# A change to a kernel

A Trainium2 kernel in raw Bass. Each change is traced through the code before it is run; then its result is given, and at the end why.

## The inputs

From the reference program:

~~~python
kernel_name = 'mk_gnn_resnorm_d1_gnn_r8_07de26'
~~~

The reference program's inputs, by name, type and shape:

~~~text
x: float32 [12500, 64]
src: int32 [400000]
dst: int32 [400000]
L0_gnn_w_lin: float32 [64, 64]
L0_gnn_b_lin: float32 [64]
L0_gnn_enc_in_w: float32 [64, 192]
L0_gnn_enc_in_b: float32 [192]
L0_gnn_enc_out_w: float32 [64, 64]
L0_gnn_enc_out_b: float32 [64]
L0_gnn_enc_ff_w: float32 [64, 64]
L0_gnn_enc_ff_b: float32 [64]
L0_gnn_pma_lin_w: float32 [64, 64]
L0_gnn_pma_lin_b: float32 [64]
L0_gnn_pma_seed: float32 [1, 64]
L0_gnn_pma_in_w: float32 [64, 192]
L0_gnn_pma_in_b: float32 [192]
L0_gnn_pma_out_w: float32 [64, 64]
L0_gnn_pma_out_b: float32 [64]
L0_gnn_pma_ff_w: float32 [64, 64]
L0_gnn_pma_ff_b: float32 [64]
L0_gnn_dec_in_w: float32 [64, 192]
L0_gnn_dec_in_b: float32 [192]
L0_gnn_dec_out_w: float32 [64, 64]
L0_gnn_dec_out_b: float32 [64]
L0_gnn_dec_ff_w: float32 [64, 64]
L0_gnn_dec_ff_b: float32 [64]
~~~

## The kernel

This version passes the check below. Parts that the changes do not touch are left out, as marked.

~~~python
from contextlib import ExitStack
import concourse.bass as bass
from concourse import mybir
ALU = mybir.AluOpType
ACT = mybir.ActivationFunctionType
F32 = mybir.dt.float32
I32 = mybir.dt.int32
BF16 = mybir.dt.bfloat16
U8 = mybir.dt.uint8
AX_X = mybir.AxisListType.X
P = 128
D = 64
DEG = 32
QUADS = P // DEG
OCT = 8
PAIRS = OCT // 2
OCTS_PER_IT = P // (QUADS * OCT)
RING = 8
MASKED = -3.0e38
FLT_MAX = 3.4028234663852886e38
EPS = 1e-5
SAMPLES = 1250
SAMPLE_TILES = 25
ROW = 3 * D
CHUNK = 4
STAGED = 16
DIRECT = 4
FILLED = 4
DIRECT_BUFFER = (0, 1, 2, 3)
PERIOD = 16
L_SCORES = 1
L_SOFTMAX = 2
L_NORM = 3
L_ATTEND = 4
L_H2 = 4
L_FF = 4
L_PMA = 4
L_BACK = 5
L_MASK2 = 8
L_SEED = 8
L_SEED_T = 9
L_WEIGHTS = 10
L_POOL = 11
L_DEC1 = 12
L_DEC2 = 13
L_OUT = 14
L_Y = 15
AT_SEARCH = -6
AT_STRETCH = -8
AT_SHIFT = -4
AT_ROWS = -15
AT_ACT_ROWS = -21
ACT_FIRST = 2 * PERIOD // 4
ACT_STEPS = range(-19, -6)
class Step:
    def __init__(self, group, at, octets):
        self.group, self.at, self.looped, self.octets = group, at, not isinstance(group, int), octets
    def octet(self, lag):
        n = self.group * PERIOD + (self.at - lag)
        return n if self.looped else min(n, self.octets)
    def batch(self, lag):
        return self.group * (PERIOD // 2) + (self.at - lag) // 2
    def iteration(self, lag):
        return self.group * (PERIOD // 4) + (self.at - lag) // 4
    def round(self, lag):
        return self.group * (PERIOD // RING) + (self.at - lag) // RING
    def period(self, lag):
        return self.group + (self.at - lag) // PERIOD
    def slot(self, lag, n):
        return (self.at - lag) % n
    def has(self, lag):
        return self.looped or 0 <= self.at - lag < self.octets
    def has_batch(self, lag):
        return (self.at - lag) % 2 == 0 and (self.looped or 0 <= self.at - lag < self.octets)
    def has_iteration(self, lag):
        return (self.at - lag) % 4 == 0 and (self.looped or 0 <= self.at - lag < self.octets)
def wait(eng, sem, count):
    if isinstance(count, int) and count <= 0:
        return
    eng.wait_ge(sem, count)
def wait_apart(eng, sem, count, passed):
    if isinstance(count, int) and count <= 0:
        return
    eng.wait_ge(sem, count)
    if not isinstance(count, int):
        eng.sem_inc(passed, 1)
def gnn_kernel(nc, a, out):
    x, src, dst = a["x"], a["src"], a["dst"]
    w = {k[len("L0_gnn_"):]: v for k, v in a.items() if k.startswith("L0_gnn_")}
    N, E = x.shape[0], src.shape[0]
    ITS = -(-N // P)
    NPAD = ITS * P
    LAST = N - (ITS - 1) * P
    FULL = ITS - 1
    CHUNKS = -(-ITS // CHUNK)
    FILLS = 2 * FILLED
    OCTETS = -(-N // (QUADS * OCT))
    STRIDE = E // SAMPLES
    WIN = STRIDE + DEG
    WIN_BYTES = 2 * WIN * 4
    assert x.shape[1] == D and SAMPLES * STRIDE == E and STRIDE % DEG == 0 and WIN < 512 and ITS % 2 == 0
    SAMPLE_ROWS = SAMPLES // SAMPLE_TILES
    assert (SAMPLES - 1) // 16 * 16 == SAMPLES - 2 and ITS - (CHUNKS - 1) * CHUNK == 2 and CHUNKS > STAGED
    assert STAGED * CHUNK * ROW == RING * OCT * ROW
    BITS = 9
    SHIFTS = 6
    FILL_AFTER = (24, 24, 24, 24, 24)
    ITEMS = [item for c in range(CHUNKS)
             for item in [("chunk", c)] + [("fill", f) for f, at in enumerate(FILL_AFTER) if at == c]]
    AHEAD = len(ITEMS)
    ITEMS += [("fill", f) for f in range(len(FILL_AFTER), FILLS)]
    def pairs_in(i):
        kind, n = ITEMS[i]
        return (min((n + 1) * CHUNK, ITS) - n * CHUNK) // 2 if kind == "chunk" else CHUNK // 2
    def place_of(i):
        kind, n = ITEMS[i]
        return n if kind == "fill" or n < STAGED else STAGED // 2 + (n - STAGED) % (STAGED // 2)
    def kept_from(i):
        kind, n = ITEMS[i]
        return n if kind == "fill" else n - STAGED // 2 if n >= STAGED else None
    def tiles_of(octet):
        if not isinstance(octet, int):
            return OCT
        return min(max(-(-N // QUADS) - octet * OCT, 0), OCT)
    LOOP_FROM = L_Y + 1
    GROUPS = (OCTETS - LOOP_FROM) // PERIOD - 1
    LOOP_TO = LOOP_FROM + PERIOD * GROUPS
    END = OCTETS + L_Y
    EARLY = (LOOP_TO - 1 - L_Y) // OCTS_PER_IT + 1
    NORM_PARTS = 7
    PARTS = [(EARLY * i // NORM_PARTS, EARLY * (i + 1) // NORM_PARTS) for i in range(NORM_PARTS)] + [(EARLY, ITS)]
    assert LOOP_TO + 1 + 2 * NORM_PARTS < END
    with ExitStack() as ctx:
        def sb(name, shape, dt=F32):
            return ctx.enter_context(nc.sbuf_tensor(name, shape, dt))
        def sem(name):
            return ctx.enter_context(nc.semaphore(name))
        win_table = nc.dram_tensor("win_table", (SAMPLES, 2 * WIN), I32).ap()
        win_bytes = win_table.rearrange("r n -> (r n)").unsqueeze(0).bitcast(U8)
        table = nc.dram_tensor("node_table", (N, ROW), F32).ap()
        gathered = sb("gathered", [P, RING, OCT * ROW])
# ... lines 142 to 156 left out
        count_turned = sb("count_turned", [P, DEG])
        count_slot = sb("count_slot", [P, ITS * DEG])
        rows = sb("rows", [P, ITS, D])
        count_seed = sb("count_seed", [P, ITS, QUADS])
        empty2 = sb("empty2", [P, P])
        scores2 = sb("scores2", [P, P])
# ... lines 163 to 173 left out
        decr = sb("decr", [D, P])
        stats = sb("stats", [P, ITS, 6])
        nonempty = sb("nonempty", [P, ITS])
        lnv = sb("lnv", [P, 5, ITS])
        ident = sb("ident", [P, P])
        fold = consts[:, 0:P]
# ... lines 180 to 182 left out
        iota_j = sb("iota_j", [P, DEG])
        node_f = sb("node_f", [P, ITS])
        eps = sb("eps", [P, 1])
        wtab = sb("wtab", [P, ROW])
# ... lines 187 to 196 left out
        wqT2, wkT2_, wvT2, wo2, wkT2, wide, wv23 = (
            borrowed[:, i * D:(i + 2) * D].rearrange("p (a b) -> p a b", a=2) for i in range(10, 24, 2))
        cols = sb("cols", [P, 24])
        COLS = ["b_lin", "ff_b", "pma_b", "seed", "bq2", "bk2", "bv2", "bo2", "bff2", "bv3", "bo3", "bff3",
                "qs", "b1", "b3", "c2", "bv1", "bo1", "bq1", "q_b"]
        col = {n: i for i, n in enumerate(COLS)}
        def c_(n, rows_=D):
            return cols[0:rows_, col[n]:col[n] + 1]
        samples = sb("samples", [P, SAMPLES])
        sample_f = lnv[0:SAMPLE_ROWS, 0, 0:SAMPLE_TILES]
        sample_diag = xp_rows[0:SAMPLE_ROWS, :, :].rearrange("p s n -> p (s n)")[
            :, 24 * D:24 * D + SAMPLES].rearrange("p (k r) -> p k r", k=SAMPLE_TILES)
        ones = pool_part[0:SAMPLE_ROWS, 0:P]
        flags = [sb(f"flags{i}", [P, n], BF16) for i, n in enumerate((SAMPLES, WIN, WIN))]
        odd_turned = sb("odd_turned", [P, 4, DEG], I32)
        win_row = sb("win_row", [P, 4])
        win_idx = sb("win_idx", [P, 4], I32)
        win_first = sb("win_first", [P, DIRECT])
        win_elem = sb("win_elem", [P, DIRECT], I32)
        windows = sb("windows", [P, 4, 2 * WIN + DEG], I32)
        sample_i = windows[0:SAMPLE_ROWS, 2, 0:SAMPLE_TILES]
        node_i = windows[:, 3, 0:ITS]
        iota_ji = windows[:, 3, ITS:ITS + DEG]
        below = sb("below", [P, 1])
        below_i = sb("below_i", [P, 1], I32)
        upto = sb("upto", [P, 1])
        below_bits = sb("below_bits", [P, BITS], I32)
        bit_of = sb("bit_of", [P, BITS], I32)
        count = sb("count", [P, 4, 1])
        count_quad = sb("count_quad", [P, 4, QUADS])
        staged = gathered[:, :, :].rearrange("p s n -> p (s n)").rearrange("p (c n) -> p c n", c=STAGED)
        turned = qT[:, 0:2, 0:2 * P]
        x_slots = hT[:, RING // 2:RING, :].rearrange("p s n -> p (s n)")
        ps = ctx.enter_context(nc.psum_tensor("ps", [P, 8, 512], F32))
        B_Q, B_HX, B_S, B_AV, B_FF, B_POOL, B_SEED = 0, 1, 2, 4, 5, 6, 7
        ps_scores = ps[:, B_S:B_S + 2, :].rearrange("p o n -> p (o n)").rearrange("p (o n) -> p o n", o=2)[:, :, 0:256]
        ps_slots = ps_scores.rearrange("p o (t j) -> p o t j", j=DEG)
        ps_iota = ps[:, B_S, 256:256 + DEG]
        ps_seed = ps[:, B_SEED, 0:P]
        ps_seedT = ps[:, B_POOL, P:2 * P]
        ps_fin = ps[:, B_POOL, 2 * P:3 * P]
        psf = ps[:, :, :].rearrange("p b n -> p (b n)")
        ps_samples = psf[:, 5 * 512:5 * 512 + SAMPLES]
        ps_counts = ps[:, B_S + 1, 256:256 + QUADS + 1]
        w_in = sem("w_in")
        w_first = sem("w_first")
        w_tab = sem("w_tab")
        w_tab_pe = sem("w_tab_pe")
        samples_in = sem("samples_in")
        samples_ps = sem("samples_ps")
        samples_sb = sem("samples_sb")
        table_in = sem("table_in")
        out_done = sem("out_done")
        pool_cst = sem("pool_cst")
        pool_zero = sem("pool_zero")
        dve_zero = sem("dve_zero")
        parts_zero = sem("parts_zero")
        dve_chain = sem("dve_chain")
        prep = sem("prep")
        prep_pe = sem("prep_pe")
        sampled = sem("sampled")
        pieces_ok = sem("pieces_ok")
        win_idx_ready = sem("win_idx_ready")
        win_first_ok = sem("win_first_ok")
        win_elem_ready = sem("win_elem_ready")
        x_turned = sem("x_turned")
        x_copied = sem("x_copied")
        tab_ps = sem("tab_ps")
        tab_even = sem("tab_even")
        tab_odd = sem("tab_odd")
        tab_out = [sem(f"tab_out{i}") for i in range(-(-CHUNKS // 4))]
        x_got = [sem(f"x_got{i}") for i in range(FILLS)]
        samples_read = sem("samples_read")
        x_in = [sem(f"x_in{i}") for i in range(6)]
        win_in = [sem(f"win_in{i}") for i in range(4)]
        odd_in = [[sem(f"odd_in{b}{q}") for q in range(QUADS)] for b in range(3)]
        act_in = [sem(f"act_in{q}") for q in range(QUADS)]
        act_idx_ok = sem("act_idx_ok")
        act_turned_ready = sem("act_turned_ready")
# ... lines 276 to 296 left out
        xp_sb = sem("xp_sb")
        back_ps = sem("back_ps")
        back_sb = sem("back_sb")
        seed_ps = sem("seed_ps")
        mask_ok = sem("mask_ok")
        s_sb = sem("s_sb")
        s_top = sem("s_top")
        s_diff = sem("s_diff")
        p_exp = sem("p_exp")
        p_sum = sem("p_sum")
        p_share = sem("p_share")
        p_norm = sem("p_norm")
        p_diag = sem("p_diag")
        m2_cmp = sem("m2_cmp")
        m2_ok = sem("m2_ok")
        s2_sb = sem("s2_sb")
        s2_top = sem("s2_top")
        s2_diff = sem("s2_diff")
        p2_exp = sem("p2_exp")
        p2_sum = sem("p2_sum")
        p2_share = sem("p2_share")
        p2_norm = sem("p2_norm")
        seedT_ps = sem("seedT_ps")
        weights2_ok = sem("weights2_ok")
        pool_ps = sem("pool_ps")
        pool_own = sem("pool_own")
        pooled_ok = sem("pooled_ok")
        fin_ps = sem("fin_ps")
        pooledT_ok = sem("pooledT_ok")
        hid1_ok = sem("hid1_ok")
        pvec_ok = sem("pvec_ok")
        hid2_ok = sem("hid2_ok")
        dec_ok = sem("dec_ok")
        decr_ok = sem("decr_ok")
        y_ok = sem("y_ok")
        stats_ok = sem("stats_ok")
        ln_ok = sem("ln_ok")
        ln_std = sem("ln_std")
        ln_inv = sem("ln_inv")
        ln_shifted = sem("ln_shifted")
        normed = sem("normed")
        pe_passed, pool_passed, dve_passed = sem("pe_passed"), sem("pool_passed"), sem("dve_passed")
        sp_passed, act_passed = sem("sp_passed"), sem("act_passed")
        block = ctx.enter_context(nc.Block())
        def gathers_of(s, lag, tiles):
            first = 1 if s.slot(lag, RING) < FILLED else 0
            return s.round(lag) * (16 * OCT) + (16 * tiles - 16 * OCT * first)
        def steps(eng, body):
            for t in range(LOOP_FROM):
                body(Step(0, t, OCTETS))
            with eng.Fori(0, GROUPS) as group:
                for k in range(PERIOD):
                    body(Step(group, LOOP_FROM + k, OCTETS))
            for t in range(LOOP_TO, END + 1):
                body(Step(0, t, OCTETS))
        WEIGHT_LOADS = []
        def vec(name, lo=0, hi=D):
            return w[name][lo:hi].rearrange("(n o) -> n o", o=1)
        def load(dst_ap, src_ap):
            WEIGHT_LOADS.append((dst_ap, src_ap))
        FIRST_LOADS = [(wlin[0:D, :], w["w_lin"]), (wraw, w["enc_in_w"]), (mats["enc_out"][:, :], w["enc_out_w"]),
                       (wlin[D:P, :], w["w_lin"])]
        load(p_in[:, :], w["pma_in_w"])
        load(d_in[:, :], w["dec_in_w"])
        load(mats["p_out"][:, :], w["pma_out_w"])
        load(mats["p_ff"][:, :], w["pma_ff_w"])
        load(mats["d_out"][:, :], w["dec_out_w"])
        load(mats["d_ff"][:, :], w["dec_ff_w"])
        load(c_("b_lin"), vec("b_lin"))
        load(cols[D:P, col["b_lin"]:col["b_lin"] + 1], vec("b_lin"))
        load(c_("bq1"), vec("enc_in_b"))
        load(c_("bv1"), vec("enc_in_b", 2 * D, 3 * D))
        load(c_("bo1"), vec("enc_out_b"))
        load(cols[D:P, col["bo1"]:col["bo1"] + 1], vec("enc_out_b"))
        load(c_("ff_b"), vec("enc_ff_b"))
        load(cols[D:P, col["ff_b"]:col["ff_b"] + 1], vec("enc_ff_b"))
        load(c_("pma_b"), vec("pma_lin_b"))
        load(cols[D:P, col["pma_b"]:col["pma_b"] + 1], vec("pma_lin_b"))
        load(c_("seed"), w["pma_seed"].rearrange("o n -> n o"))
# ... lines 376 to 383 left out
        DIAG_LOADS = [(ff_diag[0:D, 0:D], w["enc_ff_w"]), (ff_diag[D:P, D:P], w["enc_ff_w"]),
                      (pma_diag[0:D, 0:D], w["pma_lin_w"]), (pma_diag[D:P, D:P], w["pma_lin_w"])]
        ALL_WEIGHTS = 16 * (len(WEIGHT_LOADS) + len(DIAG_LOADS))
        POOL_CONSTS = 4
        X_PARTS = [(0, 12), (12, 32), (32, 52), (52, 76), (76, FULL)]
        def part_of(m):
            return sum(1 for lo, _ in X_PARTS if lo <= m) - 1 if m < FULL else len(X_PARTS)
        def by_partition(t):
            return t[0:FULL * P].rearrange("(p m) d -> p m d", m=FULL)
        @block.sync
        def _(sp):
            sp.dma_start(sample_i[:, :], dst.rearrange("(p k n) -> p k n", k=SAMPLE_TILES, n=STRIDE)[:, :, 0],
                         allow_slow_non_contiguous=True).then_inc(samples_in, 16)
            sp.wait_ge(dve_zero, 1)
            sp.dma_start(rows[0:LAST, FULL, :], x[N - LAST:N, :]).then_inc(x_in[len(X_PARTS)], 16)
            for i, (lo, hi) in enumerate(X_PARTS):
                sp.dma_start(rows[:, lo:hi, :], by_partition(x)[:, lo:hi, :]).then_inc(x_in[i], 16)
            sp.wait_ge(dve_zero, 2)
            later = WEIGHT_LOADS + DIAG_LOADS
            for i, (kind, c) in enumerate(ITEMS):
                if kind == "fill":
                    continue
                for d_, s_ in later[c:12 * len(later):12] if c < 12 else []:
                    sp.dma_start(d_, s_).then_inc(w_in, 16)
                sp.wait_ge(tab_even, i + 1)
                sp.wait_ge(tab_odd, i + 1)
                chunk = staged[:, place_of(i), :]
                if c < CHUNKS - 1:
                    sp.dma_start(by_partition(table)[:, c * CHUNK:(c + 1) * CHUNK, :],
                                 chunk.rearrange("p (m n) -> p m n", m=CHUNK)).then_inc(tab_out[c // 4], 16)
                else:
                    sp.dma_start(by_partition(table)[:, FULL - 1, :], chunk[:, 0:ROW]).then_inc(tab_out[c // 4], 16)
                    sp.dma_start(table[N - LAST:N, :], chunk[0:LAST, ROW:2 * ROW]).then_inc(tab_out[c // 4], 16)
# ... lines 417 to 424 left out
            def odd_rows(b, count):
                wait_apart(sp, odd_turned_ready, count, sp_passed)
                for q in range(QUADS):
                    _, at = nc.values_load_multi_w_load_instructions(
                        odd_turned[DEG * q:DEG * q + 1, b, :], engines=(mybir.EngineType.SP,), min_val=0,
                        max_val=(SAMPLES - 1) * WIN_BYTES,
                        skip_runtime_bounds_check_because="a count of the samples, less one, in bytes of a row")
                    for j in range(DEG):
                        sp.dma_start(windows[DEG * q + j:DEG * q + j + 1, 1 + b, 0:2 * WIN].bitcast(U8),
                                     win_bytes[:, bass.ds(at[j], WIN_BYTES)]).then_inc(odd_in[b][q], 16)
            sp.wait_ge(table_in, 64)
            with sp.Fori(0, (ITS - 6) // 4) as turn:
                for k in range(3):
                    odd_rows(k, turn * 3 + k + 1)
            odd_rows(0, (ITS - 6) // 4 * 3 + 1)
            stores = 0
            for part, (lo, end) in enumerate(PARTS):
                sp.wait_ge(normed, part + 1)
                hi = min(end, ITS - 1)
                sp.dma_start(by_partition(out)[:, lo:hi, :], rows[:, lo:hi, :]).then_inc(out_done, 16)
                stores += 1
                if end == ITS:
                    sp.dma_start(out[N - LAST:N, :], rows[0:LAST, ITS - 1, :]).then_inc(out_done, 16)
                    stores += 1
            sp.wait_ge(out_done, 16 * stores)
        @block.gpsimd
        def _(pool):
            nc.gpsimd.iota(node_i[:, 0:FULL], [[1, FULL]], 0, QUADS * FULL).then_inc(pool_cst, 1)
            nc.gpsimd.iota(node_i[:, FULL:ITS], [[1, 1]], FULL * P, QUADS).then_inc(pool_cst, 1)
            nc.gpsimd.iota(iota_ji[:, :], [[1, DEG]], 0, 0).then_inc(pool_cst, 1)
            nc.gpsimd.memset(ident[:, :], 0.0).then_inc(pool_zero, 1)
            pool.wait_ge(pool_zero, 1)
            def one_where_zero(view, pattern, base, mult=1):
                nc.gpsimd.affine_select(out=view, in_=view, compare_op=ALU.not_equal, fill=1.0, base=base,
                                        pattern=pattern, channel_multiplier=mult).then_inc(pool_cst, 1)
            one_where_zero(ident[:, :], [[-1, P]], 0)
            def gather_windows(s):
                wait_apart(pool, win_idx_ready, s.period(AT_STRETCH), pool_passed)
                at = s.slot(AT_STRETCH, PERIOD) // OCTS_PER_IT
                pool.indirect_dma_start(
                    out=windows[:, 0, 0:2 * WIN], out_offset=None, in_=win_table,
                    in_offset=bass.IndirectOffsetOnAxis(ap=win_idx[:, at:at + 1], axis=0)).then_inc(win_in[0], 16)
            def gather_direct(u):
                pool.wait_ge(win_elem_ready, u + 1)
                for c, edges in enumerate((dst, src)):
                    pool.indirect_dma_start(
                        out=windows[:, DIRECT_BUFFER[u], c * WIN:(c + 1) * WIN], out_offset=None,
                        in_=edges.rearrange("(n o) -> n o", o=1),
                        in_offset=bass.IndirectOffsetOnAxis(ap=win_elem[:, u:u + 1], axis=0)).then_inc(win_in[DIRECT_BUFFER[u]], 16)
# ... lines 474 to 478 left out
            for t in range(FILLED * OCT):
                pool.indirect_dma_start(
                    out=x_slots[:, t * D:(t + 1) * D], out_offset=None, in_=x,
                    in_offset=bass.IndirectOffsetOnAxis(ap=idx[:, 0, t:t + 1], axis=0)).then_inc(x_got[t // CHUNK], 16)
            for i in range(len(tab_out)):
                stored = 2 if i == len(tab_out) - 1 else 4
                pool.wait_ge(tab_out[i], 16 * stored)
            def step(s):
# ... lines 487 to 498 left out
                if not s.looped and s.at < FILLED:
                    return
                first = s.slot(0, PERIOD) * OCT
                for t in range(tiles_of(s.octet(0))):
                    pool.indirect_dma_start(
                        out=gathered[:, s.slot(0, RING), t * ROW:(t + 1) * ROW], out_offset=None, in_=table,
                        in_offset=bass.IndirectOffsetOnAxis(
                            ap=idx[:, first // DEG, first % DEG + t:first % DEG + t + 1], axis=0),
                    ).then_inc(g_in[s.slot(0, RING)], 16)
            steps(pool, step)
        @block.tensor
        def _(pe):
            flat = sample_diag[:, :, :].rearrange("p k r -> p (k r)")
            def spread(lo, hi):
                pe.matmul(ps_samples[:, lo:hi], ones, flat[:, lo:hi], start=True, stop=True).then_inc(samples_ps, 1)
            def both(t):
                return t.rearrange("p a b -> p (a b)")
# ... lines 516 to 531 left out
            def turn_x(i):
                kind, n = ITEMS[i]
                wait(pe, x_copied, i - 1)
                if kind == "fill":
                    pe.wait_ge(x_got[n], 16 * CHUNK)
                    for k in range(CHUNK // 2):
                        lo = (CHUNK * n + 2 * k) * D
                        mm = pe.transpose(ps[:, i % 2, k * P:(k + 1) * P], x_slots[:, lo:lo + 2 * D], ident[:, :])
                else:
                    last = min((n + 1) * CHUNK, ITS)
                    for part in sorted({part_of(m) for m in range(n * CHUNK, last)}):
                        pe.wait_ge(x_in[part], 16)
                    for k in range((last - n * CHUNK) // 2):
                        m = n * CHUNK + 2 * k
# ... lines 546 to 592 left out
            def turn(s, c, bank):
                for p in range(PAIRS):
                    lo = 2 * p * ROW + c
                    mm = pe.transpose(ps[:, bank, p * P:(p + 1) * P],
                                      gathered[:, s.slot(0, RING), lo:lo + 2 * ROW - 2:3], ident[:, :])
                return mm
# ... lines 599 to 701 left out
            def fin_op(s, lag, ready, out_, lhs, rhs):
                wait_apart(pe, ready, s.iteration(lag) + 1, pe_passed)
                if rhs is ident:
                    mm = pe.transpose(out_, lhs[:, :], rhs[0:lhs.shape[0], 0:lhs.shape[0]])
                else:
                    mm = pe.matmul(out_, lhs[:, :], rhs[:, :], start=True, stop=True)
                mm.then_inc(fin_ps, 1)
            steps(pe, step)
        @block.scalar
        def _(act):
            def copy(o, i):
                return nc.scalar.activation(o, i, ACT.Copy)
            for d_, s_ in FIRST_LOADS:
                act.dma_start(d_, s_).then_inc(w_first, 16)
            def turned_x(i):
                width = P * pairs_in(i)
                act.wait_ge(x_turned, i + 1)
                wait(act, tab_ps, i - 1)
                copy(turned[:, i % 2, 0:width], ps[:, i % 2, 0:width]).then_inc(x_copied, 1)
            def rows_even(lo, hi):
                turned_x(lo)
                for i in range(lo, hi):
                    if i + 1 < hi:
                        turned_x(i + 1)
                    act.wait_ge(tab_ps, i + 1)
                    if kept_from(i) is not None:
                        act.wait_ge(tab_out[kept_from(i) // 4], 16 * 4)
                    copy(staged[:, place_of(i), :].rearrange("p (k h n) -> p k h n", k=2, h=2)[:, 0:pairs_in(i), 0, :],
                         ps[:, 4 + i % 2, 0:pairs_in(i) * ROW].rearrange("p (k n) -> p k n", k=pairs_in(i))
                         ).then_inc(tab_even, 1)
            rows_even(0, AHEAD)
            rows_even(AHEAD, len(ITEMS))
            PLACES = [(r, i) for r in ACT_STEPS for i in range(3)]
            QUAD_PLACES = [9, 10, 10, 10]
            JOBS = [(q, DEG * i // n, DEG * (i + 1) // n) for q, n in enumerate(QUAD_PLACES) for i in range(n)]
# ... lines 737 to 800 left out
            def deviation(lo, hi, n):
                act.wait_ge(ln_ok, 5 * n)
                nc.scalar.activation(lnv[:, 3, lo:hi], lnv[:, 2, lo:hi], ACT.Sqrt, bias=eps[:, 0:1], scale=1.0
                                     ).then_inc(ln_std, 1)
            steps(act, step)
            deviation(EARLY, ITS, 2)
        @block.vector
        def _(dve):
            V = nc.vector
            chained = [0]
            def link(ins):
                chained[0] += 1
                ins.then_inc(dve_chain, 1)
                dve.wait_ge(dve_chain, chained[0])
            V.memset(rows[:, FULL, :], 0.0).then_inc(dve_zero, 1)
            V.memset(ff_diag[:, :], 0.0)
            V.memset(pma_diag[:, :], 0.0).then_inc(dve_zero, 1)
# ... lines 818 to 821 left out
            for lo, hi in ((0, 12), (12, SAMPLE_TILES)):
                V.tensor_tensor(sample_diag[:, lo:hi, :],
                                ident[0:SAMPLE_ROWS, 0:SAMPLE_ROWS].unsqueeze(1).broadcast_to(
                                    (SAMPLE_ROWS, hi - lo, SAMPLE_ROWS)),
                                sample_f[:, lo:hi].unsqueeze(2).broadcast_to((SAMPLE_ROWS, hi - lo, SAMPLE_ROWS)),
                                ALU.mult).then_inc(samples_sb, 1)
            V.memset(consts[:, :], 0.0)
            V.memset(windows[:, :, 2 * WIN:2 * WIN + DEG], 0)
# ... lines 830 to 842 left out
            PIECES = [(0, 512), (512, 1024), (1024, SAMPLES)]
            def count_piece(i):
                lo, hi = PIECES[i]
                lo = max(lo, 1)
                dve.wait_ge(samples_ps, i + 1)
                V.tensor_scalar(flags[0][:, lo:hi], ps_samples[:, lo:hi], node_f[:, 0:1], None, ALU.is_lt, ALU.add,
                                accum_out=win_row[:, i:i + 1]).then_inc(pieces_ok, 1)
            def element_of_row(u):
                dve.wait_ge(win_first_ok, u + 1)
                V.tensor_scalar(win_elem[:, u:u + 1], win_first[:, u:u + 1], float(STRIDE), float(E - WIN), ALU.mult, ALU.min
                                ).then_inc(win_elem_ready, 1)
            def weights_done(ins, n):
                ins.then_inc(w_tab, 1)
                dve.wait_ge(w_tab, n)
# ... lines 857 to 874 left out
            last = V.tensor_copy(samples[:, :], ps_samples)
            last.then_inc(samples_read, 1)
            dve.wait_ge(samples_read, 1)
            link(V.memset(samples[:, 0:1], -1.0))
# ... lines 879 to 888 left out
            def count_rows(u, h, count):
                V.tensor_scalar(flags[0][:, :], samples[:, :], node_f[:, bass.ds(u, 1)], None, ALU.is_lt, ALU.add,
                                accum_out=win_row[:, h:h + 1]).then_inc(sampled, 1)
                dve.wait_ge(sampled, count)
            def rows_of(s):
# ... lines 894 to 899 left out
                else:
# ... lines 901 to 903 left out
                    wait_apart(dve, odd_idx_ok, n, dve_passed)
                    V.transpose(odd_turned[:, at - 1, :], win_idx[:, at:at + 1].broadcast_to((P, DEG))
                                ).then_inc(odd_turned_ready, 1)
            def act_rows_of(s):
                u = s.iteration(AT_ACT_ROWS)
                n = s.period(AT_ACT_ROWS) - 1
                count_rows(u, 0, u - 1)
                V.tensor_scalar(win_idx[:, 0:1], win_row[:, 0:1], -1.0, float(WIN_BYTES), ALU.add, ALU.mult
                                ).then_inc(act_idx_ok, 1)
                wait_apart(dve, act_idx_ok, n, dve_passed)
                V.transpose(odd_turned[:, 3, :], win_idx[:, 0:1].broadcast_to((P, DEG))).then_inc(act_turned_ready, 1)
            def elements_of(u):
                count_rows(u, u % 2, u)
                V.tensor_scalar(win_first[:, u:u + 1], win_row[:, u % 2:u % 2 + 1], -1.0, None, ALU.add
                                ).then_inc(win_first_ok, 1)
                element_of_row(u)
            def direct_landed(u):
                b = DIRECT_BUFFER[u]
                dve.wait_ge(win_in[b], 32 * DIRECT_BUFFER[0:u + 1].count(b))
            def landed(s):
# ... lines 924 to 931 left out
                elif not s.looped and u < ACT_FIRST:
                    dve.wait_ge(win_in[0], 32 + 16)
                else:
                    for q in range(QUADS):
                        dve.wait_ge(act_in[q], s.period(AT_SEARCH) * (16 * DEG) - 16 * DEG)
                return at
            def count_edges(u, h, buffer):
                dst_win = windows[:, buffer, 0:WIN]
                node = node_f[:, bass.ds(u, 1)]
                V.tensor_scalar(flags[1][:, :], dst_win, node, None, ALU.is_lt, ALU.add, accum_out=below[:, :]
                                ).then_inc(found, 1)
                V.tensor_scalar(flags[2][:, :], dst_win, node, None, ALU.is_le, ALU.add, accum_out=upto[:, :]
                                ).then_inc(found, 1)
                dve.wait_ge(found, u * 2 + 2)
                V.tensor_copy(below_i[:, :], below[:, :]).then_inc(found_int, 1)
                V.tensor_scalar(count[:, h, :], upto[:, :], below[:, :], float(DEG), ALU.subtract, ALU.min
                                ).then_inc(found_int, 1)
                dve.wait_ge(found_int, u * 2 + 2)
                V.tensor_tensor(below_bits[:, :], below_i[:, :].broadcast_to((P, BITS)), bit_of[:, :], ALU.bitwise_and
                                ).then_inc(bits_ok, 1)
                V.tensor_scalar(count_quad[:, h, :], quad_of[:, :], count[:, h, :], None, ALU.mult).then_inc(count_ok, 1)
                V.transpose(count_turned[:, :], count[:, h, :].broadcast_to((P, DEG))).then_inc(bits_ok, 1)
                wait_apart(dve, bits_ok, u * 2 + 2, dve_passed)
                V.tensor_copy(count_slot[:, bass.ds(u * DEG, DEG)], count_turned[:, :])
            def shift(u, buffer, bits):
                src_win = windows[:, buffer, WIN:2 * WIN + DEG]
                for b in bits:
                    far = min((1 << b) - 1, WIN - (1 << b)) + DEG
                    V.copy_predicated(src_win[:, 0:far], below_bits[:, b:b + 1].broadcast_to((P, far)),
                                      src_win[:, 1 << b:(1 << b) + far]).then_inc(shifted, 1)
                    wait_apart(dve, shifted, u * BITS + (BITS - b), dve_passed)
            def index_of(buffer, at):
                src_win = windows[:, buffer, WIN:2 * WIN + DEG]
                V.transpose(idx[:, at, :], src_win[:, 0:DEG]).then_inc(idx_ready, 1)
            def search(u):
                direct_landed(u)
                count_edges(u, u, u)
                shift(u, u, range(BITS - 1, -1, -1))
                index_of(u, u)
            def table_odd(i):
                dve.wait_ge(tab_ps, i + 1)
                if kept_from(i) is not None:
                    dve.wait_ge(tab_out[kept_from(i) // 4], 16 * 4)
                V.tensor_copy(staged[:, place_of(i), :].rearrange("p (k h n) -> p k h n", k=2, h=2)[:, 0:pairs_in(i), 1, :],
                              ps[:, 2 + i % 2, 0:pairs_in(i) * ROW].rearrange("p (k n) -> p k n", k=pairs_in(i))
                              ).then_inc(tab_odd, 1)
# ... lines 978 to 995 left out
            def mark(ins):
                marked[0] += 1
                ins.then_inc(prep, 1)
                dve.wait_ge(prep, marked[0])
# ... lines 1000 to 1007 left out
            V.tensor_tensor(c_("bv1"), ps[0:D, 4, 2:3], c_("bv1"), ALU.add)
            link(V.tensor_scalar(c_("qs"), ps[0:D, 4, 0:1], c_("bq2"), D ** -0.5, ALU.add, ALU.mult))
            mark(V.tensor_copy(wide.rearrange("p a b -> p (a b)"), c_("qs").broadcast_to((D, P))))
            dve.wait_ge(prep_pe, 14)
            V.tensor_tensor(c_("bo1", P), c_("b_lin", P), c_("bo1", P), ALU.add).then_inc(dve_chain, 1)
            chained[0] += 1
            V.tensor_scalar(c_("q_b", P), ps[:, 6, D:D + 1], D ** -0.5, None, ALU.mult)
            V.tensor_copy(seed_u[0:D, 6:7], ps[0:D, 6, 3 * D + 1:3 * D + 2])
            V.tensor_copy(seed_u[D:P, 7:8], ps[D:P, 6, 3 * D + 1:3 * D + 2])
# ... lines 1017 to 1030 left out
            def by_slot(ap):
                return ap.rearrange("p (t j) -> p t j", j=DEG)
            iota_slots = iota_j[:, :].unsqueeze(1).broadcast_to((P, 2, DEG))
            searched = [0]
            def step(s):
                if s.has_iteration(L_Y):
                    y_rows(s)
                if s.has_batch(L_SOFTMAX):
                    n = s.batch(L_SOFTMAX)
                    dve.wait_ge(s_ps, n + 1)
                    V.tensor_tensor(
                        empty[:, :].rearrange("p (o t j) -> p o t j", o=2, j=DEG),
                        ps_iota.unsqueeze(1).unsqueeze(1).broadcast_to((P, 2, OCT, DEG)),
                        count_slot[:, bass.ds(n * 16, 16)].rearrange("p (o t) -> p o t", o=2).unsqueeze(3).broadcast_to(
                            (P, 2, OCT, DEG)), ALU.is_ge).then_inc(mask_ok, 1)
                    if s.has_iteration(L_SOFTMAX):
                        m = s.iteration(L_SOFTMAX)
                        V.tensor_copy(count_seed[:, bass.ds(m, 1), :].rearrange("p m a -> p (m a)"), ps_counts[:, 0:QUADS])
                        V.tensor_scalar(nonempty[:, bass.ds(m, 1)], ps_counts[:, QUADS:QUADS + 1], 0.0, None, ALU.is_gt
                                        ).then_inc(counts_read, 1)
                    dve.wait_ge(mask_ok, n + 1)
                    V.scalar_tensor_tensor(ps_scores, empty[:, :].rearrange("p (h n) -> p h n", h=2), MASKED, ps_scores,
                                           ALU.mult, ALU.add).then_inc(s_sb, 1)
                if s.has_batch(L_NORM):
                    pr = probs[:, s.slot(L_NORM, 4) // 2, :]
# ... lines 1056 to 1059 left out
                if s.has_batch(L_NORM):
                    dve.wait_ge(p_sum, n + 1)
                    V.reciprocal(share[:, :], total[:, :]).then_inc(p_share, 1)
                if s.has_batch(L_NORM):
                    dve.wait_ge(p_share, n + 1)
                    V.tensor_tensor(pr.rearrange("p (h t j) -> p h t j", h=2, j=DEG), ps_slots,
                                    share[:, :].rearrange("p (h t) -> p h t", h=2).unsqueeze(3).broadcast_to(
                                        (P, 2, OCT, DEG)), ALU.mult).then_inc(p_norm, 1)
                if s.has(L_H2):
                    wait(dve, av_ps, s.octet(L_H2 - 1))
                    wait(dve, ff_ps, s.octet(L_H2 + 1))
                    V.scalar_tensor_tensor(h2[:, s.slot(L_H2, 2), :], ps[:, B_AV, :], c_("bo1", P),
                                           hT[:, s.slot(L_H2, RING), :], ALU.add, ALU.add).then_inc(h2_sb, 1)
                if s.has_batch(L_SOFTMAX):
                    n = s.batch(L_SOFTMAX)
                    dve.wait_ge(s_sb, n + 1)
                    V.tensor_reduce(top[:, :].rearrange("p (h t) -> p h t", h=2), ps_slots, AX_X, ALU.max
                                    ).then_inc(s_top, 1)
                if s.has_batch(L_SOFTMAX):
                    dve.wait_ge(s_top, n + 1)
                    V.tensor_tensor(ps_slots, ps_slots,
                                    top[:, :].rearrange("p (h t) -> p h t", h=2).unsqueeze(3).broadcast_to(
                                        (P, 2, OCT, DEG)), ALU.subtract).then_inc(s_diff, 1)
                if s.has_batch(L_NORM):
                    dve.wait_ge(p_norm, n + 1)
                    wait(dve, av_ps, s.octet(L_NORM + 2))
                    to_diagonal(s, pr, 0, QUADS // 2)
                if s.has_iteration(L_WEIGHTS):
                    wait(dve, seedT_ps, s.iteration(L_WEIGHTS) + 1)
                    wait(dve, pool_ps, s.iteration(L_WEIGHTS))
                    V.tensor_tensor(
                        weights2[:, :, :, :],
                        ps_seedT.rearrange("p (c t) -> p c t", c=OCTS_PER_IT)[:, :, 0:OCT].unsqueeze(3).broadcast_to(
                            (P, OCTS_PER_IT, OCT, QUADS)),
                        quad_of[:, :].unsqueeze(1).unsqueeze(1).broadcast_to((P, OCTS_PER_IT, OCT, QUADS)),
                        ALU.mult).then_inc(weights2_ok, 1)
                if s.has_iteration(L_DEC2):
                    m = s.iteration(L_DEC2)
                    wait(dve, fin_ps, m * 6 + 3)
                    V.scalar_tensor_tensor(pvec[:, :], ps_fin[0:D, :], c_("bff2"), hid1[:, :], ALU.add, ALU.max
                                           ).then_inc(pvec_ok, 1)
                if s.has_iteration(L_OUT):
                    out_rows(s)
                part = -1 if s.looped else s.at - (LOOP_TO + 1)
                if part == 0:
                    moments(0, EARLY, 0)
                part = part // 2 - 1 if part % 2 == 0 and part // 2 <= NORM_PARTS else -1
                if part >= 0:
                    norm_shift(part)
                if s.has(L_FF):
                    wait(dve, ff_ps, s.octet(L_FF - 1))
                    wait(dve, pma_ps, s.octet(L_FF + 1))
                    V.scalar_tensor_tensor(xb[:, s.slot(L_FF, 2), :], ps[:, B_FF, :], c_("ff_b", P),
                                           h2[:, s.slot(L_FF, 2), :], ALU.add, ALU.max).then_inc(xb_sb, 1)
                if part >= 0:
                    norm_scale(part)
                if s.has_batch(L_NORM):
                    to_diagonal(s, pr, QUADS // 2, QUADS)
                if s.has_iteration(L_Y):
                    y_stats(s)
                if s.has_iteration(L_MASK2):
                    m = s.iteration(L_MASK2)
                    wait(dve, s2_sb, m)
                    dve.wait_ge(counts_read, m + 1)
                    V.tensor_tensor(empty2[:, :].rearrange("p (a j) -> p a j", j=DEG),
                                    iota_j[:, :].unsqueeze(1).broadcast_to((P, QUADS, DEG)),
                                    count_seed[:, bass.ds(m, 1), :].rearrange("p m a -> p (m a)").unsqueeze(2)
                                    .broadcast_to((P, QUADS, DEG)), ALU.is_ge).then_inc(m2_cmp, 1)
                    dve.wait_ge(m2_cmp, m + 1)
                    V.tensor_scalar(empty2[:, :], empty2[:, :], MASKED, None, ALU.mult).then_inc(m2_ok, 1)
                if s.has_iteration(L_SEED):
                    m = s.iteration(L_SEED)
                    dve.wait_ge(m2_ok, m + 1)
                    dve.wait_ge(seed_ps, s.octet(L_SEED - 4))
                    wait(dve, seedT_ps, m)
                    V.scalar_tensor_tensor(scores2[:, :], ps_seed, c_("c2", P), empty2[:, :], ALU.add, ALU.add
                                           ).then_inc(s2_sb, 1)
                if s.has_iteration(L_SEED):
                    m = s.iteration(L_SEED)
                    dve.wait_ge(s2_sb, m + 1)
                    V.tensor_reduce(top2[:, :], by_slot(scores2[:, :]), AX_X, ALU.max).then_inc(s2_top, 1)
                    dve.wait_ge(s2_top, m + 1)
                    V.tensor_tensor(by_slot(scores2[:, :]), by_slot(scores2[:, :]),
                                    top2[:, :].unsqueeze(2).broadcast_to((P, QUADS, DEG)), ALU.subtract
                                    ).then_inc(s2_diff, 1)
                if s.has_iteration(L_SEED_T):
                    m = s.iteration(L_SEED_T)
                    dve.wait_ge(p2_exp, m + 1)
                    V.tensor_reduce(total2[:, :], by_slot(scores2[:, :]), AX_X, ALU.add).then_inc(p2_sum, 1)
                    dve.wait_ge(p2_sum, m + 1)
                    V.reciprocal(share2[:, :], total2[:, :]).then_inc(p2_share, 1)
                    dve.wait_ge(p2_share, m + 1)
                    V.tensor_tensor(by_slot(scores2[:, :]), by_slot(scores2[:, :]),
                                    share2[:, :].unsqueeze(2).broadcast_to((P, QUADS, DEG)), ALU.mult
                                    ).then_inc(p2_norm, 1)
                if s.has_iteration(L_POOL):
                    m = s.iteration(L_POOL)
                    dve.wait_ge(pool_ps, m + 1)
                    V.tensor_tensor(pool_part[:, :].rearrange("p (t d) -> p t d", d=D),
                                    ps[:, B_POOL, :].rearrange("p (t d) -> p t d", d=D),
                                    tile_of[:, :].unsqueeze(2).broadcast_to((P, OCT, D)), ALU.mult
                                    ).then_inc(pool_own, 1)
                    dve.wait_ge(pool_own, m + 1)
                    wait(dve, fin_ps, m * 6 - 5 if s.looped or m > 0 else 0)
                    V.tensor_reduce(pooled[:, :], pool_part[:, :].rearrange("p (t d) -> p d t", d=D), AX_X, ALU.add
                                    ).then_inc(pooled_ok, 1)
# ... lines 1166 to 1179 left out
                if s.has_iteration(AT_ACT_ROWS) and s.slot(AT_ACT_ROWS, PERIOD) == 0 and (
                        s.looped or s.at >= 4 * ACT_FIRST + AT_ACT_ROWS):
                    act_rows_of(s)
            def to_diagonal(s, pr, first, last):
                for q in range(first, last):
                    lo = DEG * q
                    V.transpose(probs_diag[lo:lo + DEG, s.slot(L_NORM, 4) // 2, :, lo:lo + DEG],
                                pr[lo:lo + DEG, :].rearrange("p (t j) -> p t j", j=DEG)).then_inc(p_diag, 1)
            def out_rows(s):
                m = s.iteration(L_OUT)
                if s.has_iteration(L_WEIGHTS):
                    dve.wait_ge(seedT_ps, s.iteration(L_WEIGHTS) + 1)
                dve.wait_ge(fin_ps, m * 6 + 5)
                V.scalar_tensor_tensor(dec[:, :], ps_fin[0:D, :], c_("bff3"), hid2[:, :], ALU.add, ALU.max
                                       ).then_inc(dec_ok, 1)
                dve.wait_ge(dec_ok, m + 1)
                V.tensor_scalar(decr[:, :], dec[:, :], 0.0, FLT_MAX, ALU.max, ALU.min).then_inc(decr_ok, 1)
            def y_rows(s):
                if s.at == L_Y:
                    for i in range(len(x_in)):
                        dve.wait_ge(x_in[i], 16)
                m = s.iteration(L_Y)
                dve.wait_ge(fin_ps, m * 6 + 6)
                row = rows[:, bass.ds(m, 1), :].rearrange("p m d -> p (m d)")
                V.scalar_tensor_tensor(row, ps_fin[:, 0:D], nonempty[:, bass.ds(m, 1)], row, ALU.mult, ALU.add
                                       ).then_inc(y_ok, 1)
            def y_stats(s):
                m = s.iteration(L_Y)
                row = rows[:, bass.ds(m, 1), :].rearrange("p m d -> p (m d)")
                dve.wait_ge(y_ok, m + 1)
                V.bn_stats(stats[:, bass.ds(m, 1), :].rearrange("p m n -> p (m n)"), row).then_inc(stats_ok, 1)
            def moments(lo, hi, before):
                dve.wait_ge(stats_ok, hi)
                mean, half, var = (lnv[:, i, lo:hi] for i in range(3))
                done = 5 * before
                V.tensor_tensor(mean, stats[:, lo:hi, 1], stats[:, lo:hi, 4], ALU.add).then_inc(ln_ok, 1)
                V.tensor_tensor(half, stats[:, lo:hi, 1], stats[:, lo:hi, 4], ALU.subtract).then_inc(ln_ok, 1)
                V.tensor_tensor(var, stats[:, lo:hi, 2], stats[:, lo:hi, 5], ALU.add).then_inc(ln_ok, 1)
                dve.wait_ge(ln_ok, done + 3)
                V.scalar_tensor_tensor(half, half, D / 4.0, half, ALU.mult, ALU.mult).then_inc(ln_ok, 1)
                V.tensor_scalar(mean, mean, 0.5, None, ALU.mult)
                dve.wait_ge(ln_ok, done + 4)
                link(V.tensor_tensor(var, var, half, ALU.add))
                V.tensor_scalar(var, var, 1.0 / D, None, ALU.mult).then_inc(ln_ok, 1)
            def by_row(part, i):
                lo, hi = PARTS[part]
                return lnv[:, i, lo:hi].unsqueeze(2).broadcast_to((P, hi - lo, D))
            def norm_shift(part):
                lo, hi = PARTS[part]
                if lo in (0, EARLY):
                    first, last = (0, EARLY) if lo == 0 else (EARLY, ITS)
                    dve.wait_ge(ln_std, 1 if lo == 0 else 2)
                    V.reciprocal(lnv[:, 4, first:last], lnv[:, 3, first:last]).then_inc(ln_inv, 1)
                V.tensor_tensor(rows[:, lo:hi, :], rows[:, lo:hi, :], by_row(part, 0), ALU.subtract
                                ).then_inc(ln_shifted, 1)
            def norm_scale(part):
                lo, hi = PARTS[part]
                dve.wait_ge(ln_inv, 1 if lo < EARLY else 2)
                dve.wait_ge(ln_shifted, part + 1)
                V.tensor_tensor(rows[:, lo:hi, :], rows[:, lo:hi, :], by_row(part, 4), ALU.mult).then_inc(normed, 1)
            steps(dve, step)
            moments(EARLY, ITS, 1)
            norm_shift(NORM_PARTS)
            norm_scale(NORM_PARTS)
_OUT = (12500, 64)
def kernel(**inputs):
    import numpy as np
    import concourse.bacc as bacc
    from concourse.bass_utils import run_bass_kernel_spmd
    nc = bacc.Bacc("TRN2", target_bir_lowering=False, num_devices=1)
    arrays, args = {}, {}
    for name, value in inputs.items():
        arr = np.ascontiguousarray(value)
        arrays[f"in_{name}"] = arr
        args[name] = nc.dram_tensor(f"in_{name}", arr.shape, mybir.dt.from_np(arr.dtype), kind="ExternalInput").ap()
    out = nc.dram_tensor("out_rows", _OUT, F32, kind="ExternalOutput").ap()
    gnn_kernel(nc, args, out)
    r = run_bass_kernel_spmd(nc, [arrays], core_ids=[0])
    return r.results[0]["out_rows"]
~~~

## The check

Each version is built for the chip and then run in the instruction-level simulator with its race detector on. The run must end, and the outputs must be finite and agree with the reference within bounds. A version can fail by a data race, a semaphore race, a deadlock, NaN or inf, wrong values, a read of memory that it has not written, or a refusal by the build. The simulator fills memory that was never written with NaN and refuses most reads of bytes that still belong to an earlier tile.

## Change 1, to the kernel above

~~~diff
--- before.py
+++ after.py
@@ -333,7 +333,6 @@
         ln_ok = sem("ln_ok")
         ln_std = sem("ln_std")
         ln_inv = sem("ln_inv")
-        ln_shifted = sem("ln_shifted")
         normed = sem("normed")
         pe_passed, pool_passed, dve_passed = sem("pe_passed"), sem("pool_passed"), sem("dve_passed")
         sp_passed, act_passed = sem("sp_passed"), sem("act_passed")
@@ -1104,15 +1103,18 @@
                 if part == 0:
                     moments(0, EARLY, 0)
                 part = part // 2 - 1 if part % 2 == 0 and part // 2 <= NORM_PARTS else -1
+                if part == 0:
+                    inverses(0, EARLY, 1)
                 if part >= 0:
-                    norm_shift(part)
+                    lo, hi = PARTS[part]
+                    norm_rows(lo, (lo + hi) // 2)
                 if s.has(L_FF):
                     wait(dve, ff_ps, s.octet(L_FF - 1))
                     wait(dve, pma_ps, s.octet(L_FF + 1))
                     V.scalar_tensor_tensor(xb[:, s.slot(L_FF, 2), :], ps[:, B_FF, :], c_("ff_b", P),
                                            h2[:, s.slot(L_FF, 2), :], ALU.add, ALU.max).then_inc(xb_sb, 1)
                 if part >= 0:
-                    norm_scale(part)
+                    norm_rows((lo + hi) // 2, hi).then_inc(normed, 1)
                 if s.has_batch(L_NORM):
                     to_diagonal(s, pr, QUADS // 2, QUADS)
                 if s.has_iteration(L_Y):
@@ -1221,26 +1223,19 @@
                 dve.wait_ge(ln_ok, done + 4)
                 link(V.tensor_tensor(var, var, half, ALU.add))
                 V.tensor_scalar(var, var, 1.0 / D, None, ALU.mult).then_inc(ln_ok, 1)
-            def by_row(part, i):
-                lo, hi = PARTS[part]
-                return lnv[:, i, lo:hi].unsqueeze(2).broadcast_to((P, hi - lo, D))
-            def norm_shift(part):
-                lo, hi = PARTS[part]
-                if lo in (0, EARLY):
-                    first, last = (0, EARLY) if lo == 0 else (EARLY, ITS)
-                    dve.wait_ge(ln_std, 1 if lo == 0 else 2)
-                    V.reciprocal(lnv[:, 4, first:last], lnv[:, 3, first:last]).then_inc(ln_inv, 1)
-                V.tensor_tensor(rows[:, lo:hi, :], rows[:, lo:hi, :], by_row(part, 0), ALU.subtract
-                                ).then_inc(ln_shifted, 1)
-            def norm_scale(part):
-                lo, hi = PARTS[part]
-                dve.wait_ge(ln_inv, 1 if lo < EARLY else 2)
-                dve.wait_ge(ln_shifted, part + 1)
-                V.tensor_tensor(rows[:, lo:hi, :], rows[:, lo:hi, :], by_row(part, 4), ALU.mult).then_inc(normed, 1)
+            def inverses(lo, hi, n):
+                dve.wait_ge(ln_std, n)
+                V.reciprocal(lnv[:, 4, lo:hi], lnv[:, 3, lo:hi]).then_inc(ln_inv, 1)
+                dve.wait_ge(ln_inv, n)
+            def norm_rows(lo, hi):
+                for m in range(lo, hi):
+                    last = V.tensor_scalar(rows[:, m, :], rows[:, m, :], lnv[:, 0, m:m + 1], lnv[:, 4, m:m + 1],
+                                           ALU.subtract, ALU.mult)
+                return last
             steps(dve, step)
             moments(EARLY, ITS, 1)
-            norm_shift(NORM_PARTS)
-            norm_scale(NORM_PARTS)
+            inverses(EARLY, ITS, 2)
+            norm_rows(EARLY, ITS).then_inc(normed, 1)
 _OUT = (12500, 64)
 def kernel(**inputs):
     import numpy as np
~~~

### Trace

1. The diff, hunk by hunk.
 - Hunk 1 removes semaphore `ln_shifted`.
 - Hunk 2 (DVE `step`) adds `inverses(0, EARLY, 1)` when `part == 0`. It replaces `norm_shift(part)` by `norm_rows(lo, (lo + hi) // 2)`, and `norm_scale(part)` by `norm_rows((lo + hi) // 2, hi).then_inc(normed, 1)`. Buffers: `rows`, `lnv` rows 0, 3 and 4.
 - Hunk 3 removes `by_row`, `norm_shift` and `norm_scale`, and adds `inverses` (waits `ln_std`, increments and waits `ln_inv`) and `norm_rows` (one `tensor_scalar` per row).
 - The tail becomes `inverses(EARLY, ITS, 2)` and `norm_rows(EARLY, ITS).then_inc(normed, 1)`. No PSUM bank is touched.

2. Numbers. N = 12500, so ITS = 98, FULL = 97, OCTETS = ceil(12500/32) = 391. GROUPS = 375//16 - 1 = 22, LOOP_TO = 16 + 352 = 368, EARLY = 352//4 + 1 = 89, END = 406. The PARTS bounds are 0, 12, 25, 38, 50, 63, 76, 89, then (89, 98).

3. When does each part run? `part = s.at - 369`. At 369 it is 0: `moments(0, EARLY, 0)` is issued, then `part` becomes -1 and nothing else runs. At 371 it is 2, which becomes 0; at 377 it is 8, which becomes 3; at 383 it is 14, which becomes 6. Odd differences and looped steps give -1. Prologue steps are negative both before and after the halving. The new `if part == 0` stands after the reassignment, so `inverses` runs once, at 371.

4. Is any half empty, leaving `last` unset in `norm_rows`? Part 0: rows 0..5 and 6..11. Part 3 (38, 50): 38..43 and 44..49. Part 6 (76, 89): 76..81 and 82..88. Tail: 89..97. Each loop has trips and every row is covered exactly once.

5. Names. `lo` and `hi` are now locals of the DVE `step`, assigned in the first `if part >= 0` and used in the second under an unchanged `part`. The printed body of `step` has no other bare use of them; parts of `step` are left out, so nothing further is claimed there. `inverses` and `norm_rows` are defined before `steps(dve, step)` executes. No printed line still uses `ln_shifted`, `by_row`, `norm_shift` or `norm_scale`.

6. Do the waits of `inverses` resolve? `moments(0, EARLY, 0)` brings `ln_ok` to 5: three increments, then `half`, then the last `var`. ACT's `deviation` waits `5 * n` and increments `ln_std`. The early call is in the left-out part of ACT's step, but the old `norm_shift(0)` made the same wait for `ln_std` 1 at the same place in DVE's order, so no new dependence on ACT arises. The reciprocal brings `ln_inv` to 1, then DVE waits for 1. In the tail, `moments(EARLY, ITS, 1)` brings `ln_ok` to 10, `deviation(EARLY, ITS, 2)` brings `ln_std` to 2, and the second reciprocal brings `ln_inv` to 2. The added wait is on an instruction already issued by DVE, so it cannot form a cycle. Each semaphore has one incrementing engine, with exact counts.

7. Is the inverse visible when used as a pointer scalar? The Trainium skill's VectorE page warns that a same-engine statistic used as the next op's scalar is read stale without a semaphore. Here `dve.wait_ge(ln_inv, n)` stands between the reciprocal and the first `norm_rows`. Parts 1 to 6 come later in DVE's program and inherit that wait.

8. Is the mean visible? `V.tensor_scalar(mean, mean, 0.5, ...)` has no increment. After it come `link(...)`, then the `var` op that increments `ln_ok` to 5. ACT waits for 5 before its Sqrt, and DVE waits on `ln_std` before any `norm_rows`. DVE is a strict FIFO, so the later op's completion covers the halving. The chain holds for the tail with 10 and 2.

9. What of the removed `ln_shifted` wait? It separated a subtract that wrote `rows` from a multiply that read the same bytes. Both ALU operations now sit in one instruction: (row - mean) * inverse. No intermediate passes through SBUF. Two consecutive `tensor_scalar`s use different `m`, hence disjoint 64-element rows, and neither writes `lnv`. There is no read-after-write left between them.

10. Could a faster VectorE mode spoil the in-place write? The page's hazard is partial overlap with a shifted source. Here output and input have the same address and pattern, so each port reads and writes its own elements, port 1 taking the second half for both. Nothing is overwritten before its own read.

11. Earlier accesses to the rows. Row m = 88 is produced at step 4*88 + 15 = 367, the last looped step. `y_stats` reads it after `y_ok` and increments `stats_ok`; `moments(0, EARLY, 0)` waits `stats_ok` 89. From 371 on, `y_rows` handles m = 89 and above, while the parts touch 0..88. For rows 89..97 the tail waits `stats_ok` 98. No overlap is open.

12. Stores. SP waits `normed >= part + 1` and then reads `rows[:, lo:hi, :]`. Only the last row's instruction increments, e.g. row 11 for part 0. Are rows 0..10 complete by then? They precede it on DVE, and an increment attached to an engine instruction fires on its completion; the FIFO places the earlier completions before it. The first half is further back, beyond the `xb` op. Increments total 7 + 1 = 8, matching eight PARTS. The last part stores rows 89..96 and then row 97 for `LAST` partitions, all after `normed` = 8. Later DVE writes go to other rows.

13. Operand legality. `rows[:, m, :]` is [128, 64] fp32 in SBUF; `lnv[:, 0, m:m + 1]` and `lnv[:, 4, m:m + 1]` are [128, 1] fp32. The skill's scalar-operand rule asks that two pointer scalars share a dtype, and they do. All operands start at partition 0, so no quadrant mismatch exists. Operand order is subtract then mult, as the old pair computed, so values agree apart from rounding. Padding in row 97 keeps its earlier memset and statistics; its inverse comes from the same Sqrt with `eps`.

14. Weighing. No fault has been found in counts, coverage, names or operands. The riskiest new access is the read of `lnv[:, 4, m:m + 1]` as a pointer scalar straight after the reciprocal, and it is closed by `dve.wait_ge(ln_inv, n)`. Next is the single `normed` increment for many writes, closed by VectorE's FIFO completion. The forecast is that this version passes.

Verdict before the run: it passes the check (chance of passing: 93 in 100).

### Result

The version passed the check. It also gave the right result on a Trainium2 chip.

## Why change 1 passed

A near version failed with a data race:

~~~text
PsumBankConflict: PSUM bank conflict (core 0): PE WRITE(ps) and the earlier DVE READ(ps) both use PSUM bank 3, partitions 0-31, and nothing orders them: the earlier instruction is DVE instruction #6511 and engine PE is only synchronized with DVE instructions through #6510.
Prior Instruction I-11123 : DVE TensorTensor wait:S[ln_shifted]>=1 out=[dt.float32@rows_set:[[6272, 128], [1, 768]]] in=[dt.float32@rows_set:[[6272, 128], [1, 768]], dt.float32@ps_set+1824:[[4096, 128], [1, 12], [0, 64]]] op=AluOpType.mult  update:S[normed]++1
[cut]
~~~

From that version to this one (the hunks that bear on the fault; 2 others are left out):

~~~diff
--- before.py
+++ after.py
@@ -234,6 +234,4 @@
         ps_iota = ps[:, B_S, 256:256 + DEG]
         ps_seed = ps[:, B_SEED, 0:P]
-        ps_mean = ps[:, B_S, 256 + DEG:256 + DEG + ITS]
-        ps_inv = ps[:, B_S + 1, 256 + DEG:256 + DEG + ITS]
         ps_seedT = ps[:, B_POOL, P:2 * P]
         ps_fin = ps[:, B_POOL, 2 * P:3 * P]
@@ -1115,5 +1115,5 @@
                                            h2[:, s.slot(L_FF, 2), :], ALU.add, ALU.max).then_inc(xb_sb, 1)
                 if part >= 0:
-                    norm_scale(part)
+                    norm_rows((lo + hi) // 2, hi).then_inc(normed, 1)
                 if s.has_batch(L_NORM):
                     to_diagonal(s, pr, QUADS // 2, QUADS)
@@ -1220,28 +1220,21 @@
                 dve.wait_ge(ln_ok, done + 3)
                 V.scalar_tensor_tensor(half, half, D / 4.0, half, ALU.mult, ALU.mult).then_inc(ln_ok, 1)
-                V.tensor_scalar(ps_mean[:, lo:hi], mean, 0.5, None, ALU.mult)
+                V.tensor_scalar(mean, mean, 0.5, None, ALU.mult)
                 dve.wait_ge(ln_ok, done + 4)
                 link(V.tensor_tensor(var, var, half, ALU.add))
                 V.tensor_scalar(var, var, 1.0 / D, None, ALU.mult).then_inc(ln_ok, 1)
-            def by_row(part, values):
-                lo, hi = PARTS[part]
-                return values[:, lo:hi].unsqueeze(2).broadcast_to((P, hi - lo, D))
-            def norm_shift(part):
-                lo, hi = PARTS[part]
-                if lo in (0, EARLY):
-                    first, last = (0, EARLY) if lo == 0 else (EARLY, ITS)
-                    dve.wait_ge(ln_std, 1 if lo == 0 else 2)
-                    V.reciprocal(ps_inv[:, first:last], lnv[:, 3, first:last]).then_inc(ln_inv, 1)
-                V.tensor_tensor(rows[:, lo:hi, :], rows[:, lo:hi, :], by_row(part, ps_mean), ALU.subtract
-                                ).then_inc(ln_shifted, 1)
-            def norm_scale(part):
-                lo, hi = PARTS[part]
-                dve.wait_ge(ln_inv, 1 if lo < EARLY else 2)
-                dve.wait_ge(ln_shifted, part + 1)
-                V.tensor_tensor(rows[:, lo:hi, :], rows[:, lo:hi, :], by_row(part, ps_inv), ALU.mult).then_inc(normed, 1)
+            def inverses(lo, hi, n):
+                dve.wait_ge(ln_std, n)
+                V.reciprocal(lnv[:, 4, lo:hi], lnv[:, 3, lo:hi]).then_inc(ln_inv, 1)
+                dve.wait_ge(ln_inv, n)
+            def norm_rows(lo, hi):
+                for m in range(lo, hi):
+                    last = V.tensor_scalar(rows[:, m, :], rows[:, m, :], lnv[:, 0, m:m + 1], lnv[:, 4, m:m + 1],
+                                           ALU.subtract, ALU.mult)
+                return last
             steps(dve, step)
             moments(EARLY, ITS, 1)
-            norm_shift(NORM_PARTS)
-            norm_scale(NORM_PARTS)
+            inverses(EARLY, ITS, 2)
+            norm_rows(EARLY, ITS).then_inc(normed, 1)
 _OUT = (12500, 64)
 def kernel(**inputs):
~~~

The easiest place to break is where the per-row mean and inverse live while the last octets still run. Part 0 is scaled at step 371, and the steps go on to `END` = 406, so the tensor engine is still writing score banks beside this work. Here both scalars stay in SBUF, as `lnv[:, 0, m:m + 1]` and `lnv[:, 4, m:m + 1]`, so `norm_rows` touches no PSUM bank. The inverse is made visible first by `dve.wait_ge(ln_inv, n)`, and a semaphore wait is one of the remedies that the Trainium skill's VectorE page gives for a statistic read stale as the next instruction's scalar operand.

The near version put the inverse in `ps_inv`, at `B_S + 1`, column 256 + 32. The message reads `ps_set+1824`, which is 3 * 512 + 288, with 12 rows of 64: part 0's multiply in `norm_scale`. That is bank 3, half of `ps_scores`. PE was ordered with DVE only through #6510, the read was #6511, and no semaphore made a PE write to that bank wait for it. Disjoint columns give no protection: the skill's PSUM page states that two engines on one bank and quadrant at once collide.

The deciding rule, ordering per bank and quadrant, comes from that page and the message. The version also passed on the chip; the near version on a chip is not run.

The trace in hindsight. The forecast was right. Steps 7 and 9 decided it: the wait on `ln_inv` covers the pointer scalar, and both operations now sit in one instruction, so removing `ln_shifted` leaves nothing open. Step 1 noted "No PSUM bank is touched", but the later steps did not name bank ordering as the risk this placement avoids. Step 6 relied on an early `deviation` call in left-out lines, supported by the old wait at the same place; step 5 left other uses of `lo` and `hi` in left-out lines open. Step 13 on the padding rows of row 97 rests on `nonempty` values that are not shown; they are not stored. The run and the chip result settle the first two doubts.

To carry over. When per-row constants for a late vector pass are moved between SBUF and PSUM, check which engine still writes that bank and quadrant and which semaphore orders it after each read, even at disjoint columns. When they are pointer scalars, check the wait between the instruction that produces them and the first use.
